# A change to a kernel

A Trainium2 kernel in raw Bass. Each change is traced through the code before it is run; then its result is given, and at the end why.

## The inputs

From the reference program:

~~~python
kernel_name = 'mk_flamingo_gated_d2_seqx_r4_f0cb65'
~~~

The reference program's inputs, by name, type and shape:

~~~text
x: float32 [16, 100, 256]
ctx_1024: float32 [16, 361, 256]
mask_Bx1xSxS2_bk1: bool [16, 1, 100, 361]
g_xattn: float32 [2]
g_ffn: float32 [2]
L0_xattn_Wq: float32 [256, 256]
L0_xattn_bq: float32 [256]
L0_xattn_Wk: float32 [256, 256]
L0_xattn_bk: float32 [256]
L0_xattn_Wv: float32 [256, 256]
L0_xattn_bv: float32 [256]
L0_xattn_Wo: float32 [256, 256]
L0_xattn_bo: float32 [256]
L0_ffn_W_gate_router: float32 [256, 8]
L0_ffn_expert_bias: float32 [8]
L0_ffn_Wg: float32 [8, 256, 192]
L0_ffn_Wu: float32 [8, 256, 192]
L0_ffn_Wd: float32 [8, 192, 256]
L0_ffn_Wg_s: float32 [256, 192]
L0_ffn_Wu_s: float32 [256, 192]
L0_ffn_Wd_s: float32 [192, 256]
L1_xattn_W_q: float32 [256, 256]
L1_xattn_W_k: float32 [256, 256]
L1_xattn_W_v: float32 [256, 256]
L1_xattn_W_o: float32 [256, 256]
L1_xattn_b_o: float32 [256]
L1_ffn_gate_W: float32 [8, 256]
L1_ffn_gate_b: float32 [8]
L1_ffn_wi_W: float32 [1024, 256]
L1_ffn_wi_b: float32 [1024]
L1_ffn_wo_W: float32 [256, 1024]
L1_ffn_wo_b: float32 [256]
L1_ffn_lora_A: float32 [8, 4, 256]
L1_ffn_lora_B: float32 [8, 1024, 4]
~~~

## The kernel

This version passes the check below. Parts that the changes do not touch are left out, as marked.

~~~python
import concourse.bass as bass
from concourse import mybir
from contextlib import ExitStack
F32 = mybir.dt.float32
F32R = mybir.dt.float32r
BF16 = mybir.dt.bfloat16
U8 = mybir.dt.uint8
U32 = mybir.dt.uint32
ALU = mybir.AluOpType
ACT = mybir.ActivationFunctionType
AX = mybir.AxisListType
B, S, S2, D, H = 16, 100, 361, 256, 16
HD = D // H
P = 128
KT = D // P
# ... lines 16 to 18 left out
GT = GB * S
NKT = -(-S2 // P)
KROWS = [min(P, S2 - t * P) for t in range(NKT)]
HQ = 4
NHG = H // HQ
SBANKS = (2, 3)
SBANKS0 = (2, 3, 0, 1)
Q3_AT = (7, 10)
QBANK = (0, 2, 6, 6)
E, F = 8, 192
FTOT = F + E * F
NFT0 = -(-F // P) + E * F // P
# ... lines 31 to 43 left out
def build(nc, io, out):
    ctx = ExitStack()
    with ctx:
        def sb(name, shape, dt=F32):
            return ctx.enter_context(nc.sbuf_tensor(name, shape, dt))
        def sem(name):
            return ctx.enter_context(nc.semaphore(name))
        def dram(name, shape, dt):
            return nc.dram_tensor(name, shape, dt, kind="Internal").ap()
        ps = ctx.enter_context(nc.psum_tensor("ps", [P, 8, 512], F32))
# ... lines 54 to 60 stand in the diff
        bo_b = [sb(f"bo_b{l}", [S, D]) for l in range(2)]
        gates = sb("gates", [P, 4])
        stat = sb("stat", [S, B, 6])
        mean_var = sb("mean_var", [S, B, 2])
        var_eps = sb("var_eps", [S, B])
        rstd = sb("rstd", [S, B])
        neg_half = sb("neg_half", [S, B])
        xn = sb("xn", [S, GB, D])
        xT = sb("xT", [P, KT, B * S])
# ... lines 70 to 74 left out
        s_started = sem("counts_started")
        s_ident = sem("ident_loaded")
        s_bias = sem("key_query_bias_loaded")
        s_const = sem("const_loaded")
        s_x = [sem(f"x_or_router_weights_loaded{g}") for g in range(NG)]
        s_wbc = s_x
        s_wa = [{n: sem(f"attn{l}_w{n}") for n in "kqvo"} for l in range(2)]
        s_wq = [sem(f"wq_scaled{l}") for l in range(2)]
        s_wf = [sem(f"ffn_weights{l}") for l in range(2)]
        s_setup = sem("setup_vec")
        s_gates = sem("gates_ready")
        s_wg = sem("router_and_gate_weights_loaded")
# ... lines 87 to 92 left out
        sn = {n: sem(f"norm_{n}") for n in ("stat", "mv", "veps", "rstd", "xn", "xnT", "xT")}
        sq = [{n: sem(f"q_{n}{u}") for n in ("ready", "q1", "rest1", "q2", "q3", "stored")} for u in range(2)]
        JQ = NG // 2
        AN = ("k_ready", "k1", "k_rest1", "k2", "k3", "v_ready", "v_copied", "bias", "biasT", "s_ready", "max",
              "mhi", "msplit", "mT", "mp", "sT", "exp", "pv", "o_copied", "oT", "rec", "on", "onv", "onT", "onT_copied", "wo",
              "addb", "x")
        sa = [{n: sem(f"a{l}_{n}") for n in AN if l == 0 or n not in ("bias", "biasT", "onv")} for l in range(2)]
# ... lines 100 to 105 stand in the diff
                                          "whi", "wlo", "xh", "xl", "hi", "lo")}
        s1 = {n: sem(f"f1_{n}") for n in ("lgT", "lg_copied", "lg", "rt", "rT", "rT_copied", "h_ready", "h", "y",
                                          "y_copied", "yT", "x", "whi", "wlo", "xh", "xl", "hi", "lo", "rTl")}
        s_ones = sem("ones_kept")
        s_rows = sem("stack_rows_restored")
        s_vones = sem("value_ones_restored")
        s_out = sem("out_stored")
        GA = E1 * R1 + E1
        T = {}
        def overlay(place, *groups):
            base, end = nc.sbuf_base, nc.sbuf_base
            for group in groups:
                with ExitStack() as scope:
                    for name, shape, dt in group:
                        T[name] = scope.enter_context(nc.sbuf_tensor(name, shape, dt))
                    end = max(end, nc.sbuf_base)
            ctx.enter_context(nc.sbuf_tensor(place, [P, (end - base) // 4], F32))
        def asb(name, shape, dt=F32):
            return ctx.enter_context(nc.sbuf_tensor(name, shape, dt))
# ... lines 125 to 139 left out
        overlay("stack_place",
# ... lines 141 to 149 left out
                + [("wih", [P, KT, F1], F32R), ("BTh", [E1 * R1, F1], F32R), ("woh", [P, NFT1, D], F32R),
                   ("rTh", [E1 * R1, B * S], F32R), ("rTl", [E1 * R1, B * S], F32R)])
        kp, kr, lgT, yT, prob, wbc, xh, xl = (T[n] for n in ("kp", "kr", "lgT", "yT", "prob", "wbc", "xh", "xl"))
        qr, qp, gu, hh, hlo, hhi, KS, QS, masku, maskTu, biasq, biasT = (
            [T[f"{n}{p}"] for p in range(2)]
            for n in ("qr", "qp", "gu", "hh", "hlo", "hhi", "KS", "QS", "masku", "maskTu", "biasq", "biasT"))
        V1 = [T[f"V1_{p}"] for p in range(2)]
        wT, wrT = T["wrT"][0:E, :], T["wrT"]
        Wg, Wu, Wd, Wgh, Wuh, Wdh, Wgl, Wul, Wdl = (T[f"W{n}{part}"] for part in ("", "h", "l") for n in "gud")
# ... lines 159 to 165 stand in the diff
        mp = asb("mp", [MROWS * H, S], BF16)
        ident_bf = asb("ident_bf", [P, P], BF16)
        rec = asb("rec", [S, H])
        Wr = asb("Wr", [P, KT, E])
        ebias = asb("ebias", [S, E])
        sc = asb("sc", [S, B, E])
        bsc = asb("bsc", [S, B, E])
        mx8 = asb("mx8", [S, B, 8])
        ix8 = asb("ix8", [S, B, 8], U32)
# ... lines 175 to 190 left out
        def keys(n):
            return KROWS[n]
        def tile_rows0(i):
            return F - P if i == 1 else P
        def scaled(i):
            return sum(1 + (t * P // F != (t * P + P - 1) // F) for t in range(i - 1))
# ... lines 197 to 206 stand in the diff
            def ctx_load(l, n, p, fresh):
                a, d = sa[l], sd
# ... lines 209 to 215 stand in the diff
                    sp.sem_inc(s_held, 1)
                sp.dma_start(masku[p][:, :], io["mask"][n]).then_inc(s_mask[p], 16)
                sp.dma_start(maskTu[p][:, :, :], io["maskT"][n]).then_inc(s_mask[p], 16)
            def k_store(l, n, p, idx):
                a, d = sa[l], sd
                if idx > 0 if isinstance(idx, int) else True:
                    for half in range(2):
                        sp.wait_ge(d["kload"][half][p], 32 * idx)
# ... lines 224 to 233 left out
            def k_load(l, n, p, idx, half, fresh):
                a, d = sa[l], sd
                if half == 0:
                    sp.wait_ge(d["kst"][p], 16 * len(KRUNS) * (idx + 1))
                    sp.sem_inc(s_held, 1)
                if not fresh:
                    sp.wait_ge(a["sT"], START + NKT * NHG * (n - 2) + NKT * NHG // 2 * (half + 1))
# ... lines 241 to 264 left out
            def small_vectors():
                sp.dma_start(bv_b[:, :], io["L0_xattn_bv"].partition_broadcast(S)).then_inc(s_const, 16)
                sp.dma_start(bo_b[0][:, :], io["L0_xattn_bo"].partition_broadcast(S)).then_inc(s_const, 16)
                sp.dma_start(bo_b[1][:, :], io["L1_xattn_b_o"].partition_broadcast(S)).then_inc(s_const, 16)
                sp.dma_start(gates[:, 0:2], io["g_xattn"].partition_broadcast(P)).then_inc(s_const, 16)
                sp.dma_start(gates[:, 2:4], io["g_ffn"].partition_broadcast(P)).then_inc(s_const, 16)
                sp.dma_start(iota8[:, :], io["iota8"].partition_broadcast(S)).then_inc(s_const, 16)
                sp.dma_start(ebias[:, :], io["L0_ffn_expert_bias"].partition_broadcast(S)).then_inc(s_const, 16)
                sp.dma_start(gb_b[:, :], io["L1_ffn_gate_b"].partition_broadcast(S)).then_inc(s_const, 16)
                sp.dma_start(wob[:, :], io["L1_ffn_wo_b"]).then_inc(s_const, 16)
            def ffn0_weights(j):
                if j == 0:
                    sp.dma_start(Wr[:, :, :], io["L0_ffn_W_gate_router"].rearrange("(k p) e -> p k e", p=P)).then_inc(s_wg, 16)
                w, sh, ro = ((Wg, "L0_ffn_Wg_s", "L0_ffn_Wg"), (Wu, "L0_ffn_Wu_s", "L0_ffn_Wu"))[j]
                loaded = (s_wg, s_wf[0])[j]
                sp.dma_start(w[:, :, 0:F], io[sh].rearrange("(k p) f -> p k f", p=P)).then_inc(loaded, 16)
                for k in range(KT):
                    sp.dma_start(w[:, k, F:FTOT].rearrange("p (e f) -> p e f", e=E),
                                 io[ro][:, k * P:(k + 1) * P].rearrange("e p f -> p e f")).then_inc(loaded, 16)
            def later_weights():
                ffn0_weights(1)
                sp.dma_start(Wd[:, 0, :], io["L0_ffn_Wd_s"][0:P]).then_inc(s_wf[0], 16)
                sp.dma_start(Wd[0:F - P, 1, :], io["L0_ffn_Wd_s"][P:F]).then_inc(s_wf[0], 16)
                sp.dma_start(Wd[:, 2:, :], io["L0_ffn_Wd"].rearrange("e f d -> (e f) d").rearrange("(t p) d -> p t d", p=P)).then_inc(s_wf[0], 16)
                for n in "kqvo":
                    sp.dma_start(w_attn[1][n][:, :, :], io[f"L1_xattn_W_{n}"].rearrange("(k p) n -> p k n", p=P)).then_inc(s_wa[1][n], 16)
                sp.dma_start(WgA[:, :, 0:E1 * R1], io["loraAT"].rearrange("(k p) n -> p k n", p=P)).then_inc(s_wf[1], 16)
                sp.dma_start(WgA[:, :, E1 * R1:GA], io["gateT"].rearrange("(k p) n -> p k n", p=P)).then_inc(s_wf[1], 16)
                sp.dma_start(wib[:, :], io["L1_ffn_wi_b"]).then_inc(s_wf[1], 16)
# ... lines 294 to 305 stand in the diff
                if l == 1:
                    sp.wait_ge(sa[0]["x"], START + B)
                ctx_load(l, 0, 0, True)
                if l == 0:
                    x_load()
                ctx_load(l, 1, 1, True)
                if l == 0:
# ... lines 313 to 316 left out
                    sp.wait_ge(s_setup, NSETUP)
                    sp.dma_start(KS[0][SROWS:KSROWS, :], KS[1][SROWS:KSROWS, :]).then_inc(s_rows, 16)
                    sp.dma_start(KS[0][0:SROWS, H * S2:], KS[1][0:SROWS, H * S2:]).then_inc(s_rows, 16)
                    sp.dma_start(scr_ones, KS[1][SROWS:KSROWS, :]).then_inc(s_ones, 16)
                    sp.dma_start(scr_pad, KS[1][0:SROWS, H * S2:]).then_inc(s_ones, 16)
                if l == 1:
                    sp.wait_ge(s0["y"], START + NFT0 * NG)
                    sp.wait_ge(s_ones, 32)
                    for p in range(2):
                        sp.dma_start(KS[p][SROWS:KSROWS, :], scr_ones).then_inc(s_rows, 16)
                        sp.dma_start(KS[p][0:SROWS, H * S2:], scr_pad).then_inc(s_rows, 16)
# ... lines 328 to 332 left out
                sp.wait_ge(sq[0]["stored"], START + 16 * NST * (l * JQ + 1))
# ... lines 334 to 380 left out
        def _(pool):
# ... lines 382 to 454 left out
            def scale_hidden(g):
                for i in range(2, NFT0):
# ... lines 457 to 465 left out
                    else:
                        half = F * (e + 1) - (i - 2) * P
# ... lines 468 to 482 left out
        def _(act):
# ... lines 484 to 487 left out
            act.dma_start(ident[:, :], io["ident"]).then_inc(s_ident, 16)
            act.dma_start(w0[1][:, :, :], io["L0_xattn_Wq"].rearrange("(k p) n -> p k n", p=P)).then_inc(s_wa[0]["q"], 16)
            act.dma_start(w0[2][:, :, :], io["L0_xattn_Wv"].rearrange("(k p) n -> p k n", p=P)).then_inc(s_wa[0]["v"], 16)
            act.dma_start(w0[3][:, :, :], io["L0_xattn_Wo"].rearrange("(k p) n -> p k n", p=P)).then_inc(s_wa[0]["o"], 16)
            act.wait_ge(s_started, 3)
            act.wait_ge(s_bias, 32)
            nc.scalar.activation(bq4[0][:, :], bq4[0][:, :], ACT.Copy, scale=SCALE).then_inc(s_wq[0], 1)
            def norm(p, g):
                act.wait_ge(sn["xnT"], START + GB + B * p + GB * (g + 1))
                bank = NBANKS[p][g]
                nc.scalar.activation(xT[:, :, g * GT:(g + 1) * GT], ps[:, bank:bank + KT, 0:GT], ACT.Copy).then_inc(sn["xT"], 1)
            def scale_q(l):
                act.wait_ge(s_wa[l]["q"], 16)
                nc.scalar.activation(w_attn[l]["q"][:, :, :], w_attn[l]["q"][:, :, :], ACT.Copy, scale=SCALE).then_inc(s_wq[l], 1)
# ... lines 502 to 509 left out
            def q_second(l, g):
                u, j = g % 2, g // 2
                q = sq[u]
                act.wait_ge(q["rest1"], START + KT * (l * JQ + j + 1))
                nc.scalar.activation(qp[u][:, 1, :, :], qr[u][:, :, :], ACT.Copy).then_inc(q["q2"], 1)
            def copy_logits(l, g):
# ... lines 516 to 521 stand in the diff
                    act.wait_ge(d["kst"][stored[0]], 16 * len(KRUNS) * stored[1])
                act.wait_ge(a["k_ready"], START + KT * n + m + 1)
                nc.scalar.activation(kp[:, 0, m, :], ps[:, 4 + m, 0:S2], ACT.Identity, bias=bk[l][:, m:m + 1]).then_inc(a["k1"], 1)
            def k_second(l, n):
                a = sa[l]
                act.wait_ge(a["k_rest1"], START + KT * (n + 1))
                nc.scalar.activation(kp[:, 1, :, :], kr[:, :, :], ACT.Copy).then_inc(a["k2"], 1)
            def v_copy(l, n, p, part):
                a = sa[l]
                act.wait_ge(a["v_ready"], START + 2 * n + part + 1)
                if part == 0:
                    nc.scalar.activation(V1[p][:, 0:2, :, 0:HD],
                                         ps[:, 4, :].rearrange("p (t h e) -> p t h e", t=2, h=H), ACT.Copy).then_inc(a["v_copied"], 1)
                else:
                    nc.scalar.activation(V1[p][0:KROWS[2], 2, :, 0:HD],
                                         ps[0:KROWS[2], 5, 0:D].rearrange("p (h e) -> p h e", h=H), ACT.Copy).then_inc(a["v_copied"], 1)
            def copy_o(l, b):
                a = sa[l]
                act.wait_ge(a["pv"], START + NHG * (b + 2))
                nc.scalar.activation(oT_sb[:, :], ps[:, 6, 0:HQ * S], ACT.Copy).then_inc(a["o_copied"], 1)
            def copy_on(l, b):
                a = sa[l]
                act.wait_ge(a["onT"], START + b + 1)
                nc.scalar.activation(onT[:, :, :], ps[:, 7, 0:KT * S], ACT.Copy).then_inc(a["onT_copied"], 1)
            def exps(l, b, hg, tiles):
                a = sa[l]
                if 0 in tiles:
                    act.wait_ge(a["pv"], START + NHG * b + hg + 1)
                for t in tiles:
                    c = hg * NKT + t
                    act.wait_ge(a["sT"], START + NKT * NHG * b + c + 1)
                    nc.scalar.activation(prob[0:KROWS[t], t, hg, :], ps[0:KROWS[t], c % 2, 0:HQ * S],
                                         ACT.Exp).then_inc(a["exp"], 1)
            def max_load(l, n, p, loaded, bank):
                a, d = sa[l], sd
# ... lines 557 to 559 left out
                nc.scalar.activation(mp[:, :], ps[0:MROWS * H, bank, 0:S], ACT.Copy).then_inc(a["mp"], 1)
                act.wait_ge(a["mp"], START + n + 1)
                act.dma_start(QS[p][SROWS:KSROWS, :, :], mp[:, :]).then_inc(d["mload"][p], 16)
# ... lines 563 to 572 stand in the diff
                        v_copy(l, b + 1, 1 - u, part)
                else:
                    high(ffn[l], *EARLY[l][1][:2])
                    norm(2 * l + 1, 0)
                exps(l, b, 2, range(NKT))
                if not has_b:
                    norm(2 * l + 1, 1)
# ... lines 580 to 593 stand in the diff
                    scale_q(l)
                k_second(l, 0)
                if l == 0:
                    norm(Q0, 0)
                    act.wait_ge(s_setup, NSETUP)
# ... lines 599 to 609 left out
                for m in range(KT):
                    k_first(l, 1, m, (0, l * IB + 1))
                k_second(l, 1)
# ... lines 613 to 616 left out
                if l == 0:
                    act.wait_ge(s_ident, 16)
                    nc.scalar.activation(ident_bf[:, :], ident[:, :], ACT.Copy).then_inc(s_gates, 1)
# ... lines 620 to 629 stand in the diff
                step(l, 1, 1, l * IB, True, True, True, True)
                with act.Fori(1, B // 2 - 2) as i:
                    for u in range(2):
                        step(l, 2 * i + u, u, i + l * IB, True, True, True, True)
# ... lines 634 to 652 left out
            def high(s, dst, src):
                nc.scalar.activation(dst, src, ACT.Copy).then_inc(s["whi"], 1)
            def tokens_high(s, g, ups, count):
                act.wait_ge(s[ups], START + count * g)
                nc.scalar.activation(xh[:, :, :], xT[:, :, bass.ds(g * GT, GT)], ACT.Copy).then_inc(s["xh"], 1)
# ... lines 658 to 663 left out
            def copy_router(part):
                g0, g1 = PARTS[part]
                act.wait_ge(s0["wT"], START + part + 1)
                nc.scalar.activation(wT[:, g0 * GT:g1 * GT].rearrange("e (g n) -> e g n", n=GT), ps[0:E, 4 + g0:4 + g1, 0:GT],
                                     ACT.Copy).then_inc(s0["wT_copied"], 1)
# ... lines 669 to 672 left out
            def hidden_high(i, g):
                rows = tile_rows0(i)
                act.wait_ge(s0["y"], START + NFT0 * g + max(i - 1, 0))
                if i < 2:
                    act.wait_ge(s0["gu"], START + NFT0 * g + i + 1)
                else:
                    act.wait_ge(s0["h"], START + scaled(NFT0 - 1) * g + scaled(i))
                nc.scalar.activation(hhi[i % 2][0:rows, :], hh[i % 2][0:rows, :], ACT.Copy).then_inc(s0["hi"], 1)
            def group0(g, first, last):
                for i in range(NFT0):
                    rows = tile_rows0(i)
                    act.wait_ge(s0["g"], START + NFT0 * g + i + 1)
                    act.wait_ge(s0["gu"], START + NFT0 * g + max(i - 1, 0))
                    nc.scalar.activation(sg[i % 2][0:rows, :], ps[0:rows, i % 2, 0:GT], ACT.Silu).then_inc(s0["silu"], 1)
                    if first and i == 1:
# ... lines 688 to 690 left out
                    if first and i == 5:
                        norm(F0, GE)
                    if first and i == 7:
                        copy_logits(0, GE)
                    if first and i == 8:
# ... lines 696 to 701 stand in the diff
                if not last:
                    tokens_high(s0, g + 1, "u", NFT0)
                act.wait_ge(s0["y"], START + NFT0 * (g + 1))
                nc.scalar.activation(yT[:, :, :], ps[:, 4:4 + KT, 0:GT], ACT.Copy).then_inc(s0["y_copied"], 1)
# ... lines 706 to 710 left out
            act.dma_start(wiT[:, :, :], io["wiT"].rearrange("(k p) n -> p k n", p=P)).then_inc(s_wf[1], 16)
            act.dma_start(woT[:, :, :], io["woT"].rearrange("(t p) n -> p t n", p=P)).then_inc(s_wf[1], 16)
            act.dma_start(BT[:, :], io["loraBT"]).then_inc(s_wf[1], 16)
            attn(1)
            high(s1, woh[:, :, :], woT[:, :, :])
            def copy_lora(part):
                g0, g1 = PARTS[part]
                act.wait_ge(s1["rT"], START + part + 1)
                nc.scalar.activation(rTh[:, g0 * GT:g1 * GT].rearrange("e (g n) -> e g n", n=GT), ps[0:E1 * R1, 4 + g0:4 + g1, 0:GT],
                                     ACT.Copy).then_inc(s1["rT_copied"], 1)
            copy_lora(0)
            def group1(g, first, last):
                for i in range(NFT1):
# ... lines 724 to 727 left out
                    nc.scalar.activation(hhi[i % 2][:, :], hh[i % 2][:, :], ACT.Copy).then_inc(s1["hi"], 1)
# ... lines 729 to 743 left out
            group1(NG - 1, False, True)
        @block.vector
        def _(dve):
# ... lines 747 to 752 stand in the diff
                nc.vector.bn_stats(stat[:, b, :], x_sb[:, b, :]).then_inc(sn["stat"], 1)
            def stats_end(p, b0, b1):
                dve.wait_ge(sn["stat"], START + B * p + b1)
                for b in range(b0, b1):
                    nc.vector.bn_aggr(mean_var[:, b, :], stat[:, b, :]).then_inc(sn["mv"], 1)
            def norm(p, g):
                dve.wait_ge(sn["rstd"], START + NG * p + g + 1)
                if p > 0:
                    dve.wait_ge((sa[0], s0, sa[1])[p - 1]["x"], START + GB * (g + 1))
                for t in range(GB):
                    b = g * GB + t
                    dve.wait_ge(sn["xnT"], START + B * p + b + 1)
                    nc.vector.tensor_scalar(xn[:, t, :], x_sb[:, b, :], mean_var[:, b, 0:1], rstd[:, b:b + 1],
                                            ALU.subtract, ALU.mult).then_inc(sn["xn"], 1)
            def q_rest(l, g):
# ... lines 768 to 770 left out
                for m in range(KT):
                    dve.wait_ge(q["q1"], START + KT * (l * JQ + j) + m + 1)
                    nc.vector.scalar_tensor_tensor(qr[u][:, m, :], ps[:, QBANK[g] + m, 0:GT], bq4[l][:, m:m + 1], qp[u][:, 0, m, :],
                                                   ALU.add, ALU.subtract).then_inc(q["rest1"], 1)
# ... lines 775 to 824 left out
            def lora_low(part):
                g0, g1 = PARTS[part]
                t = slice(g0 * GT, g1 * GT)
# ... lines 828 to 833 stand in the diff
                    dve.wait_ge(a["k3"], START + n)
                dve.wait_ge(a["k1"], START + KT * n + m + 1)
                nc.vector.scalar_tensor_tensor(kr[:, m, :], ps[:, 4 + m, 0:S2], bk[l][:, m:m + 1], kp[:, 0, m, :],
                                               ALU.add, ALU.subtract).then_inc(a["k_rest1"], 1)
            def maxima(l, n, p, h0, h1, banks):
                a = sa[l]
                if h0 == 0:
                    if l == 0:
                        dve.wait_ge(a["bias"], START + n + 1)
                        dve.sem_inc(s_held, 1)
                    dve.wait_ge(a["mT"], START + n)
                    dve.sem_inc(s_held, 1)
                for h in range(h0, h1):
                    if l == 0:
                        dve.wait_ge(a["s_ready"], START + H * n + h + 1)
                        dve.sem_inc(s_held, 1)
                        nc.vector.tensor_tensor_reduce(ps[0:S, banks[h % len(banks)], 0:S2], ps[0:S, banks[h % len(banks)], 0:S2], biasq[p][:, :], 1.0,
                                                       -3.0e38, ALU.add, ALU.max, mx[:, h:h + 1]).then_inc(a["max"], 1)
                    else:
                        dve.wait_ge(a["s_ready"], START + H * n + h + 1)
                        nc.vector.reduce_max(mx[:, h:h + 1], ps[0:S, banks[h % len(banks)], 0:S2], axis=AX.X).then_inc(a["max"], 1)
            def split_max(l, n):
                a = sa[l]
                dve.wait_ge(a["max"], START + H * (n + 1))
# ... lines 858 to 860 left out
                nc.vector.tensor_copy(mxs[:, 0:H], mxb[:, :]).then_inc(a["msplit"], 1)
                nc.vector.scalar_tensor_tensor(mxs[:, H:MROWS * H], mx[:, :], -1.0, mxb[:, :],
                                               ALU.mult, ALU.subtract).then_inc(a["msplit"], 1)
            def divide(l, b):
# ... lines 865 to 870 left out
                dst = on if l == 0 else onv
                nc.vector.tensor_tensor(dst[:, :].rearrange("q (h e) -> q h e", h=H), o[:, :, 0:HD],
                                        bc(rec[:, :].unsqueeze(2), [S, H, HD]), ALU.mult).then_inc(a["on"], 1)
# ... lines 874 to 876 left out
            def add_bias(l, b):
                a = sa[l]
                dve.wait_ge(a["wo"], START + b + 1)
                nc.vector.tensor_tensor(xb[:, :], ps[0:S, 7, D:2 * D], bo_b[l][:, :], ALU.add).then_inc(a["addb"], 1)
# ... lines 881 to 884 left out
                                               ALU.mult, ALU.add).then_inc(a["x"], 1)
                stats(2 * l + 1, b, a["x"], b + 1)
            def step(l, b, u, i, has_o, has_k, has_2, has_b):
# ... lines 888 to 898 stand in the diff
                    maxima(l, b + 1, 1 - u, 9, H, SBANKS)
                    split_max(l, b + 1)
# ... lines 901 to 911 stand in the diff
                    norm(Q0, 0)
                    norm(Q0, 1)
# ... lines 914 to 917 left out
                else:
                    for m in range(KT):
                        k_rest(l, 0, m)
                    q_rest(l, 0)
                    norm(Q1, GE)
                for m in range(KT):
                    k_rest(l, 1, m)
# ... lines 925 to 934 stand in the diff
                    dve.wait_ge(s_gates, 2)
                step(l, 0, 0, l * IB, False, True, True, True)
                step(l, 1, 1, l * IB, True, True, True, True)
                with dve.Fori(1, B // 2 - 2) as i:
                    for u in range(2):
                        step(l, 2 * i + u, u, i + l * IB, True, True, True, True)
# ... lines 941 to 994 left out
            def group0(g, first, last):
                for i in range(NFT0):
                    rows = tile_rows0(i)
                    dve.wait_ge(s0["silu"], START + NFT0 * g + i + 1)
                    dve.wait_ge(s0["u"], START + NFT0 * g + i + 1)
                    if i < 2:
                        dve.wait_ge(s0["y"], START + NFT0 * g)
                        dst = hh[i % 2]
                    else:
                        dve.wait_ge(s0["h"], START + scaled(NFT0 - 1) * g + scaled(max(i - 2, 1)))
                        dst = gu[i % 2]
                    nc.vector.tensor_tensor(dst[0:rows, :], ps[0:rows, 2 + i % 2, 0:GT], sg[i % 2][0:rows, :],
                                            ALU.mult).then_inc(s0["gu"], 1)
                    if first and i == 0:
                        for j, (wrows, t) in enumerate(((P, slice(0, 1)), (F - P, slice(1, 2)), (P, slice(2, NFT0)))):
                            low(s0, 2 * KT + j + 1, Wdl[0:wrows, t, :], Wd[0:wrows, t, :], Wdh[0:wrows, t, :])
                    if i > 0:
                        hidden_low(s0, i - 1, NFT0 * g, tile_rows0(i - 1))
                    if first and i == 3:
# ... lines 1014 to 1019 stand in the diff
                if not last:
                    tokens_low(s0, g + 1)
# ... lines 1022 to 1034 left out
            def group1(g, first, last):
# ... lines 1036 to 1041 left out
                if first:
                    lora_low(1)
                if not last:
# ... lines 1045 to 1047 left out
            with dve.Fori(1, NG - 1) as g:
                group1(g, False, False)
            group1(NG - 1, False, True)
# ... lines 1051 to 1056 stand in the diff
                if before:
                    pe.wait_ge(sn["xT"], START + NG * p + before[-1] + 1)
                for t in range(GB):
                    pe.wait_ge(sn["xn"], START + B * p + GB * g + t + 1)
# ... lines 1061 to 1063 left out
                    x.then_inc(sn["xnT"], 1)
            def project_q(l, g, m):
                q = sq[g % 2]
                if m == 0:
                    pe.wait_ge(sn["xT"], START + NG * 2 * l + (g + 1 if g < 1 + l else NG))
                    if g == 3:
                        pe.wait_ge(sq[0]["rest1"], START + KT * JQ * (l + 1))
# ... lines 1071 to 1074 left out
            def logits(l, g):
# ... lines 1076 to 1080 left out
                pe.wait_ge(sn["xT"], START + NG * (2 * l + 1) + g + 1)
# ... lines 1082 to 1085 left out
                for k in range(KT):
                    x = mm(ps[0:n, LBANK[g], 0:GT], w[:, k, :], xT[:, k, g * GT:(g + 1) * GT], start=k == 0, stop=k == KT - 1)
                x.then_inc(s["lgT"], 1)
            def turn_logits(l, part):
                s, n = ((s0, E), (s1, GA))[l]
                g0, g1 = PARTS[part]
                pe.wait_ge(s["lg_copied"], START + g1)
                for b in range(g0 * GB, g1 * GB):
# ... lines 1094 to 1120 stand in the diff
                a = sa[l]
                if not isinstance(n, int) or H * n + h >= len(banks):
                    pe.wait_ge(a["max"], START + H * n + h + 1 - len(banks))
                mm(ps[0:S, banks[h % len(banks)], 0:S2], QS[p][0:SROWS, h, :], KS[p][0:SROWS, h * S2:(h + 1) * S2],
                   start=True, stop=True).then_inc(a["s_ready"], 1)
            def turn_max(l, n, done, bank):
# ... lines 1127 to 1131 left out
                nc.tensor.transpose(ps[0:MROWS * H, bank, 0:S], mxs[:, :], ident[0:S, 0:S]).then_inc(a["mT"], 1)
            def score_T(l, b, p, hg, t):
                a = sa[l]
                c = hg * NKT + t
                pe.wait_ge(a["exp"], START + NKT * NHG * b + c + 1)
                dst = ps[:, c % 2, 0:HQ * S]
                if l == 0:
                    rows = KROWS[t]
# ... lines 1140 to 1176 left out
            def step(l, b, u, i, has_o, has_k, has_2, has_b):
                a, d = sa[l], sd
                def next_score(h):
                    if has_b:
                        if h % HH == 0:
                            pe.wait_ge(d["kload"][h // HH][1 - u], 32 * (i + u + 1))
                        score(l, b + 1, 1 - u, h, SBANKS)
                next_score(0)
# ... lines 1185 to 1190 stand in the diff
                    pe.wait_ge(a["biasT"], START + b + 1)
# ... lines 1192 to 1197 stand in the diff
                    next_score(4 + t)
                    score_T(l, b, u, 1, t)
                weigh(l, b, u, 0)
# ... lines 1201 to 1203 left out
                if not has_b:
# ... lines 1205 to 1216 left out
                if not has_b:
# ... lines 1218 to 1220 left out
                for t in range(NKT):
                    score_T(l, b, u, 3, t)
                    if t == 1 and has_b:
                        turn_max(l, b + 1, b, 7)
# ... lines 1225 to 1242 stand in the diff
                def queries(g):
                    for m in range(KT):
                        project_q(l, g, m)
                if l == 0:
                    pe.wait_ge(s_setup, NSETUP)
                    norm(Q0, 0)
                    values()
# ... lines 1250 to 1252 left out
                if l == 0:
                    norm(Q0, 2)
                    norm(Q0, 3)
# ... lines 1256 to 1267 stand in the diff
                pe.sem_inc(sa[l]["exp"], 2)
                pe.sem_inc(sa[l]["pv"], NHG)
                for half in range(2):
                    pe.wait_ge(sd["kload"][half][0], 32 * (l * IB + 1))
                for h in range(H):
                    score(l, 0, 0, h, SBANKS0)
# ... lines 1274 to 1276 left out
                for u in range(2):
                    pe.wait_ge(sq[u]["rest1"], START + KT * JQ * (l + 1))
# ... lines 1279 to 1308 left out
            pe.sem_inc(sn["xnT"], GB)
            pe.wait_ge(s_ident, 16)
            attn(0)
            def spread_weights(part):
                g0, g1 = PARTS[part]
                pe.wait_ge(s0["rt"], START + 12 * (part + 1))
# ... lines 1315 to 1324 stand in the diff
                    pe.wait_ge(s0["xl"], START + g + 1)
                pe.wait_ge(s0["silu"], START + NFT0 * g + max(i - 1, 0))
                for k in range(KT):
                    x = split_mm(ps[:, i % 2, 0:GT], (Wgh[:, k, cols], Wgl[:, k, cols]), (xh[:, k, :], xl[:, k, :]),
                                 k == 0, k == KT - 1)
                x.then_inc(s0["g"], 1)
                pe.wait_ge(s0["gu"], START + NFT0 * g + max(i - 1, 0))
                for k in range(KT):
                    x = split_mm(ps[:, 2 + i % 2, 0:GT], (Wuh[:, k, cols], Wul[:, k, cols]), (xh[:, k, :], xl[:, k, :]),
                                 k == 0, k == KT - 1)
                x.then_inc(s0["u"], 1)
            def down0(i, g):
                rows = tile_rows0(i)
                if i == 0:
                    pe.wait_ge(s0["y_copied"], START + g)
                pe.wait_ge(s0["lo"], START + NFT0 * g + i + 1)
                for m in range(KT):
                    cols = slice(m * P, (m + 1) * P)
# ... lines 1343 to 1387 left out
            def up1(i, g):
                cols = slice(i * P, (i + 1) * P)
# ... lines 1390 to 1394 left out
            def lora1(i, g):
                cols, tok = slice(i * P, (i + 1) * P), bass.ds(g * GT, GT)
                split_mm(ps[:, i % 2, 0:GT], (BTh[:, cols], BTl[:, cols]), (rTh[:, tok], rTl[:, tok]),
                         False, True).then_inc(s1["h_ready"], 1)
            def down1(i, g):
# ... lines 1400 to 1402 left out
                for m in range(KT):
                    cols = slice(m * P, (m + 1) * P)
# ... lines 1405 to 1443 left out
def kernel(**inputs):
# ... lines 1445 to 1460 left out
    rows = np.zeros((B, NKT * P, S), mask.dtype)
# ... lines 1462 to 1470 left out
    arrays, io = {}, {}
    for n, v in lay.items():
        v = np.ascontiguousarray(v)
        arrays[f"in_{n}"] = v
        io[n] = nc.dram_tensor(f"in_{n}", v.shape, mybir.dt.from_np(v.dtype), kind="ExternalInput").ap()
# ... lines 1476 to 1479 left out
~~~

## The check

Each version is built for the chip and then run in the instruction-level simulator with its race detector on. The run must end, and the outputs must be finite and agree with the reference within bounds. A version can fail by a data race, a semaphore race, a deadlock, NaN or inf, wrong values, a read of memory that it has not written, or a refusal by the build. The simulator fills memory that was never written with NaN and refuses most reads of bytes that still belong to an earlier tile.

## Change 1, to the kernel above

~~~diff
--- before.py
+++ after.py
@@ -54,7 +54,7 @@
         x_sb = sb("x_sb", [S, B, D])
         ident = sb("ident", [P, P])
         iota8 = sb("iota8", [S, E])
-        w_attn = [{n: sb(f"w{n}{l}", [P, KT, D]) for n in "qkvo"} for l in range(2)]
+        w_attn = [{n: sb(f"w{n}{l}", [P, KT, D]) for n in "qo"} for l in range(2)]
         bq4 = [sb(f"bq4_{l}", [P, KT]) for l in range(2)]
         bk = [sb(f"bk_{l}", [P, KT]) for l in range(2)]
         bv_b = sb("bv_b", [S, D])
@@ -100,6 +100,7 @@
         sd = {n: [sem(f"a_{n}{p}") for p in range(2)] for n in ("ctx", "kst", "mload")}
         sd["kload"] = [[sem(f"a_kload{half}{p}") for p in range(2)] for half in range(2)]
         s_mask = [sem(f"mask_loaded{p}") for p in range(2)]
+        sc_hi, sc_lo = sem("context_hi"), sem("context_lo")
         IB = B // 2
         s0 = {n: sem(f"f0_{n}") for n in ("lgT", "lg_copied", "lg", "sc", "rt", "wT", "wT_copied", "w_stored",
                                           "g", "u", "silu", "gu", "h", "y", "y_copied", "yT", "x",
@@ -159,7 +160,18 @@
         wiT, woT, BT, wih, woh, BTh, wil, wol, BTl = (
             T[n] for n in ("wiT", "woT", "BT", "wih", "woh", "BTh", "wil", "wol", "BTl"))
         rTh, rTl, oT_sb, on, onv, onT, xb = (T[n] for n in ("rTh", "rTl", "oT_sb", "on", "onv", "onT", "xb"))
-        cT = [asb(f"cT{p}", [P, KT, S2]) for p in range(2)]
+        overlay("context_place",
+                [(f"cT{p}", [P, KT, NKT * P], F32) for p in range(2)]
+                + [(f"w{n}{l}", [P, KT, D], F32) for l in range(2) for n in "kv"],
+                [(f"cTl{p}", [P, KT, NKT * P], F32R) for p in range(2)]
+                + [(f"w{n}l{l}", [P, KT, D], F32R) for l in range(2) for n in "kv"])
+        cT, cTl = ([T[f"{n}{p}"] for p in range(2)] for n in ("cT", "cTl"))
+        cTh = [asb(f"cTh{p}", [P, KT, NKT * P], F32R) for p in range(2)]
+        wkvh = {n: asb(f"w{n}h", [P, KT, D], F32R) for n in "kv"}
+        wkvl = [{n: T[f"w{n}l{l}"] for n in "kv"} for l in range(2)]
+        for l in range(2):
+            for n in "kv":
+                w_attn[l][n] = T[f"w{n}{l}"]
         mx = asb("mx", [S, H])
         mxb = asb("mxb", [S, H], BF16)
         mxs = asb("mxs", [S, MROWS * H])
@@ -197,10 +209,15 @@
         def tile_col0(i):
             return i * P if i < 2 else F + (i - 2) * P
         NCONST = 16 * 9
-        NSETUP = 7
+        NSETUP = 9
         s_held = sem("held_waits")
         START = 1
-        COUNTED = [v for d in (sn, *sq, sa[0], s0, sa[1], s1) for v in d.values()]
+        def part_of(l, what):
+            return START + l * (B + 2) + ({"k": 1, "v": 3}[what] if isinstance(what, str) else
+                                          2 if isinstance(what, int) and what == 0 else what + 3)
+        def ctx_width(l, n):
+            return NKT * P if l == 0 and isinstance(n, int) and n < 2 else S2
+        COUNTED = [sc_hi, sc_lo] + [v for d in (sn, *sq, sa[0], s0, sa[1], s1) for v in d.values()]
         block = ctx.enter_context(nc.Block())
         @block.sync
         def _(sp):
@@ -209,7 +226,7 @@
                 if not fresh:
                     sp.wait_ge(a["v_ready"], START + 2 * (n - 1))
                     sp.sem_inc(s_held, 1)
-                sp.dma_start(cT[p][:, :, :], io["ctxT"][n]).then_inc(d["ctx"][p], 16)
+                sp.dma_start(cT[p][:, :, 0:S2], io["ctxT"][n]).then_inc(d["ctx"][p], 16)
             def mask_load(n, p, fresh):
                 if not fresh:
                     sp.wait_ge(sa[0]["biasT"], START + n - 1)
@@ -294,12 +311,11 @@
             def step(l, b, u, i, has_ctx, has_k):
                 if has_k:
                     k_store(l, b + 2, u, i + 1)
-                if has_ctx:
-                    ctx_load(l, b + 3, 1 - u, False)
-                if has_k:
                     for half in range(2):
                         k_load(l, b + 2, u, i + 1, half, False)
                         q_load(l, b + 2, u, half)
+                        if half == 0 and has_ctx:
+                            ctx_load(l, b + 3, 1 - u, False)
                 if l == 0 and has_ctx:
                     mask_load(b + 3, 1 - u, False)
             def attn(l):
@@ -516,6 +532,18 @@
                 s, n = ffn[l], (E, GA)[l]
                 act.wait_ge(s["lgT"], START + g + 1)
                 nc.scalar.activation(lgT[0:n, g * GT:(g + 1) * GT], ps[0:n, LBANK[g], 0:GT], ACT.Copy).then_inc(s["lg_copied"], 1)
+            def ctx_high(l, n, p, idx):
+                act.wait_ge(sd["ctx"][p], 16 * (idx + 1))
+                c = ctx_width(l, n)
+                nc.scalar.activation(cTh[p][:, :, 0:c], cT[p][:, :, 0:c], ACT.Copy).then_inc(sc_hi, 1)
+            def kv_high(l, n):
+                act.wait_ge(s_wa[l][n], 16)
+                nc.scalar.activation(wkvh[n][:, :, :], w_attn[l][n][:, :, :], ACT.Copy).then_inc(sc_hi, 1)
+            def split_first(l):
+                kv_high(l, "k")
+                ctx_high(l, 0, 0, l * IB)
+                kv_high(l, "v")
+                ctx_high(l, 1, 1, l * IB)
             def k_first(l, n, m, stored):
                 a, d = sa[l], sd
                 if m == 0 and stored is not None:
@@ -563,10 +591,15 @@
             def step(l, b, u, i, has_o, has_k, has_2, has_b):
                 exps(l, b, 0, (0,))
                 if has_2:
-                    k_second(l, b + 2)
-                exps(l, b, 0, (1, 2))
+                    k_first(l, b + 2, 0, (1 - u, i + 1 + u))
+                exps(l, b, 0, (1,))
+                if has_2:
+                    k_first(l, b + 2, 1, None)
+                exps(l, b, 0, (2,))
                 if has_o:
                     copy_on(l, b - 1)
+                if has_2:
+                    k_second(l, b + 2)
                 exps(l, b, 1, range(NKT))
                 if has_b:
                     for part in range(2):
@@ -580,14 +613,15 @@
                 exps(l, b, 3, range(NKT))
                 if has_b:
                     max_load(l, b + 1, 1 - u, (u, i + 1), 7)
-                if has_k:
-                    k_first(l, b + 3, 0, (u, i + 2))
                 copy_o(l, b)
                 if has_k:
-                    k_first(l, b + 3, 1, None)
+                    ctx_high(l, b + 3, 1 - u, i + 1 + u)
             def attn(l):
                 if l == 1:
                     act.wait_ge(s0["w_stored"], START + 32)
+                if l == 0:
+                    act.wait_ge(s_setup, NSETUP)
+                    split_first(0)
                 for m in range(KT):
                     k_first(l, 0, m, (1, IB) if l else None)
                 if l == 0:
@@ -620,10 +654,9 @@
                     act.wait_ge(s_const, NCONST)
                     nc.scalar.activation(gates[:, :], gates[:, :], ACT.Tanh).then_inc(s_gates, 1)
                 q_first(l, 2)
-                for m in range(KT):
-                    k_first(l, 2, m, (1, l * IB + 1))
                 q_second(l, 2)
                 max_load(l, 0, 0, (1, IB) if l else None, 0)
+                ctx_high(l, 2, 0, l * IB + 1)
                 q_first(l, 3)
                 q_second(l, 3)
                 step(l, 0, 0, l * IB, False, True, True, True)
@@ -696,6 +729,8 @@
                         scores(1)
                     if first and i == 12:
                         copy_router(1)
+                    if last and i == NFT0 - 2:
+                        split_first(1)
                     if last and i - 1 in NORM_AT:
                         norm(Q1, NORM_AT.index(i - 1))
                 hidden_high(NFT0 - 1, g)
@@ -747,6 +782,8 @@
             nc.vector.memset(bq4[1][:, :], 0.0).then_inc(s_setup, 1)
             nc.vector.memset(bk[1][:, :], 0.0).then_inc(s_setup, 1)
             nc.vector.memset(ps[:, 6, :], 0.0).then_inc(s_setup, 1)
+            for p in range(2):
+                nc.vector.memset(cT[p][:, :, S2:], 0.0).then_inc(s_setup, 1)
             def stats(p, b, done, count):
                 dve.wait_ge(done, START + count)
                 dve.sem_inc(s_held, 1)
@@ -828,6 +865,19 @@
                 dve.wait_ge(s1["rT_copied"], START + part + 1)
                 nc.vector.tensor_tensor(rTl[:, t].rearrange("e (g n) -> e g n", n=GT), ps[0:E1 * R1, 4 + g0:4 + g1, 0:GT],
                                         rTh[:, t].bitcast(F32).rearrange("e (g n) -> e g n", n=GT), ALU.subtract).then_inc(s1["rTl"], 1)
+            def ctx_low(l, n, p):
+                dve.wait_ge(sc_hi, part_of(l, n))
+                c = ctx_width(l, n)
+                nc.vector.tensor_tensor(cTl[p][:, :, 0:c], cT[p][:, :, 0:c], cTh[p][:, :, 0:c].bitcast(F32), ALU.subtract).then_inc(sc_lo, 1)
+            def kv_low(l, n):
+                dve.wait_ge(sc_hi, part_of(l, n))
+                nc.vector.tensor_tensor(wkvl[l][n][:, :, :], w_attn[l][n][:, :, :], wkvh[n][:, :, :].bitcast(F32),
+                                        ALU.subtract).then_inc(sc_lo, 1)
+            def split_first(l):
+                kv_low(l, "k")
+                ctx_low(l, 0, 0)
+                kv_low(l, "v")
+                ctx_low(l, 1, 1)
             def k_rest(l, n, m):
                 a = sa[l]
                 if m == 0:
@@ -888,11 +938,15 @@
                 if has_b:
                     maxima(l, b + 1, 1 - u, 0, 2, SBANKS)
                 if has_2:
-                    k_rest(l, b + 2, 1)
+                    k_rest(l, b + 2, 0)
                 if has_o:
                     divide(l, b - 1)
                 if has_b:
-                    maxima(l, b + 1, 1 - u, 2, 9, SBANKS)
+                    maxima(l, b + 1, 1 - u, 2, 4, SBANKS)
+                if has_2:
+                    k_rest(l, b + 2, 1)
+                if has_b:
+                    maxima(l, b + 1, 1 - u, 4, 9, SBANKS)
                 if has_o:
                     add_bias(l, b - 1)
                 if has_b:
@@ -901,11 +955,12 @@
                 if has_o:
                     add_attention(l, b - 1)
                 if has_k:
-                    k_rest(l, b + 3, 0)
+                    ctx_low(l, b + 3, 1 - u)
             def attn(l):
                 if l == 0:
                     stats_x(0)
                     stats_x(1)
+                    split_first(0)
                     stats_x(2)
                     for m in range(KT):
                         k_rest(l, 0, m)
@@ -925,10 +980,9 @@
                 q_rest(l, 1)
                 maxima(l, 0, 0, 0, 3, SBANKS0)
                 q_rest(l, 2)
-                maxima(l, 0, 0, 3, 8, SBANKS0)
-                k_rest(l, 2, 0)
-                maxima(l, 0, 0, 8, H, SBANKS0)
+                maxima(l, 0, 0, 3, H, SBANKS0)
                 split_max(l, 0)
+                ctx_low(l, 2, 0)
                 q_rest(l, 3)
                 if l == 0:
                     dve.wait_ge(s_const, NCONST)
@@ -1014,6 +1068,8 @@
                         norm(F0, GE)
                     if first and i == 9:
                         route(1)
+                    if last and i == NFT0 - 2:
+                        split_first(1)
                     if last and i + 1 in NORM_AT:
                         norm(Q1, NORM_AT.index(i + 1))
                 hidden_low(s0, NFT0 - 1, NFT0 * g, P)
@@ -1051,6 +1107,10 @@
         @block.tensor
         def _(pe):
             mm = nc.tensor.matmul
+            def split_mm(dst, w_parts, x_parts, first, last):
+                for j, (wp, xp) in enumerate(((0, 0), (0, 1), (1, 0))):
+                    x = mm(dst, w_parts[wp], x_parts[xp], start=first and j == 0, stop=last and j == 2)
+                return x
             def norm(p, g):
                 banks = NBANKS[p]
                 before = [j for j in range(g) if banks[j] == banks[g]]
@@ -1094,27 +1154,28 @@
                     c = (b - g0 * GB) * n
                     x = nc.tensor.transpose(ps[0:S, 6 + part, c:c + n], lgT[0:n, b * S:(b + 1) * S], ident[0:n, 0:n])
                 x.then_inc(s["lg"], 1)
-            def project_k(l, n, p, idx, m):
-                a, d = sa[l], sd
+            def project_k(l, n, p, m):
+                a = sa[l]
                 if m == 0:
-                    pe.wait_ge(d["ctx"][p], 16 * (idx + 1))
+                    pe.wait_ge(sc_lo, part_of(l, n))
                 if isinstance(n, int) and n == 2:
                     pe.wait_ge(a["k_rest1"], START + KT + m + 1)
                 elif not isinstance(n, int) or n > 2:
                     pe.wait_ge(a["v_copied"], START + 2 * (n - 2) + m + 1)
                 elif n == 1:
                     pe.wait_ge(a["v_copied"], START + m + 1)
+                cols = slice(m * P, (m + 1) * P)
                 for k in range(KT):
-                    x = mm(ps[:, 4 + m, 0:S2], w_attn[l]["k"][:, k, m * P:(m + 1) * P], cT[p][:, k, :],
-                           start=k == 0, stop=k == KT - 1)
+                    x = split_mm(ps[:, 4 + m, 0:S2 + S2 % 2], (wkvh["k"][:, k, cols], wkvl[l]["k"][:, k, cols]),
+                                 (cTh[p][:, k, 0:S2 + S2 % 2], cTl[p][:, k, 0:S2 + S2 % 2]), k == 0, k == KT - 1)
                 x.then_inc(a["k_ready"], 1)
             def project_v(l, n, p, t, k, last_k):
                 a = sa[l]
                 if t != 1 and k == 0:
                     pe.wait_ge(a["k_rest1"], START + KT * last_k + t // 2 + 1)
-                dst = ps[0:KROWS[t], 4 + t // 2, (t % 2) * D:(t % 2 + 1) * D]
-                x = mm(dst, cT[p][:, k, t * P:t * P + KROWS[t]], w_attn[l]["v"][:, k, :],
-                       start=k == 0, stop=k == KT - 1)
+                rows = slice(t * P, (t + 1) * P)
+                x = split_mm(ps[:, 4 + t // 2, (t % 2) * D:(t % 2 + 1) * D], (cTh[p][:, k, rows], cTl[p][:, k, rows]),
+                             (wkvh["v"][:, k, :], wkvl[l]["v"][:, k, :]), k == 0, k == KT - 1)
                 if t > 0 and k == KT - 1:
                     x.then_inc(a["v_ready"], 1)
             def score(l, n, p, h, banks):
@@ -1185,6 +1246,8 @@
                 next_score(1)
                 if has_o:
                     turn_o(l, b - 1, b)
+                if has_2:
+                    project_k(l, b + 2, u, 0)
                 next_score(2)
                 next_score(3)
                 if l == 0:
@@ -1192,6 +1255,8 @@
                 pe.wait_ge(d["mload"][u], 16 * (i + 1))
                 for t in range(NKT):
                     score_T(l, b, u, 0, t)
+                    if t == 1 and has_2:
+                        project_k(l, b + 2, u, 1)
                 if has_o:
                     turn_on(l, b - 1)
                 for t in range(NKT):
@@ -1225,18 +1290,13 @@
                 if not has_b:
                     norm(2 * l + 1, 2)
                     logits(l, 1)
-                if has_k:
-                    project_k(l, b + 3, 1 - u, i + 1 + u, 0)
                 weigh(l, b, u, 2)
                 weigh(l, b, u, 3)
-                if has_k:
-                    project_k(l, b + 3, 1 - u, i + 1 + u, 1)
             def attn(l):
-                pe.wait_ge(s_wa[l]["k"], 16)
                 for m in range(KT):
-                    project_k(l, 0, 0, l * IB, m)
+                    project_k(l, 0, 0, m)
                 def values():
-                    pe.wait_ge(s_wa[l]["v"], 16)
+                    pe.wait_ge(sc_lo, part_of(l, "v"))
                     for t in range(NKT):
                         for k in range(KT):
                             project_v(l, 0, 0, t, k, 0)
@@ -1256,12 +1316,10 @@
                 else:
                     values()
                 for m in range(KT):
-                    project_k(l, 1, 1, l * IB, m)
+                    project_k(l, 1, 1, m)
                 queries(1)
                 if l == 1:
                     norm(Q1, GE)
-                for m in range(KT):
-                    project_k(l, 2, 0, 1 + l * IB, m)
                 queries(2)
                 pe.wait_ge(s_wa[l]["o"], 16)
                 pe.wait_ge(sq[1]["rest1"], START + KT * (l * JQ + 1))
@@ -1315,10 +1373,6 @@
                 for b in range(g0 * GB, g1 * GB):
                     x = nc.tensor.transpose(ps[0:E, 4 + b // GB, (b % GB) * S:(b % GB + 1) * S], wtok[:, b, :], ident[0:S, 0:S])
                 x.then_inc(s0["wT"], 1)
-            def split_mm(dst, w_parts, x_parts, first, last):
-                for j, (wp, xp) in enumerate(((0, 0), (0, 1), (1, 0))):
-                    x = mm(dst, w_parts[wp], x_parts[xp], start=first and j == 0, stop=last and j == 2)
-                return x
             def up0(i, g):
                 cols = slice(tile_col0(i), tile_col0(i) + P)
                 if i == 0:
~~~

### Trace

1. Hunks in order.
 - `w_attn` keeps only q and o at first. Semaphores `sc_hi`, `sc_lo` are added.
 - `overlay("context_place", ...)`: F32 `cT0/1` and `wk/wv`, with F32R `cTl0/1` and `w*l*` on the same bytes. `cTh`, `wkvh` are new.
 - `NSETUP` goes from 7 to 9. `part_of`, `ctx_width` are added, and `COUNTED` grows.
 - SP: `ctx_load` writes `0:S2` and moves after the first half of `k_load`/`q_load`.
 - ACT: `ctx_high`, `kv_high`, `split_first`; `k_first(b+3)` becomes `k_first(b+2)`, and `k_second` moves after `copy_on`.
 - DVE: two memsets, `ctx_low`, `kv_low`, `split_first`; both `k_rest(b+2)` now fall in step b.
 - PE: `split_mm` moves up; `project_k` and `project_v` use split operands in banks 4 and 5; `project_k(b+2)` runs inside step b.

2. Do the overlay groups line up? Each `cT` takes 2*384*4 = 3072 B and each weight 2*256*4 = 2048 B. Both groups list p0, p1, then l0 k, v, l1 k, v. So `cTl[p]` lies exactly on `cT[p]` and `wkvl[l][n]` on `w_attn[l][n]`; the subtraction is elementwise in place with equal shapes. The place is 14336 B. Context and key/value storage goes from 5776+8192 = 13968 to 14336+6144+4096 = 24576 B, a growth of 10608 B. The total cannot be formed, because the other allocations are left out.

3. Who writes the padding? `S2` is 361, and PE reads columns to 362 for keys and to 384 for values. `nc.vector.memset(cT[p][:, :, S2:], 0.0)` fills 361..383 of both buffers. ACT reads 384 columns only after `act.wait_ge(s_setup, NSETUP)`; seven earlier increments plus two give 9. For layer 0, n=0 and n=1, `ctx_width` is 384, so both `cTh` and `cTl` get zero padding under their own names. Later loads and splits touch `0:361` only, so the zeros remain, through layer 1 too. No unwritten byte is read.

4. `part_of` counts. Both engines run k, ctx0, v, ctx1, ctx2, then n: START plus 1, 2, 3, 4, 5, n+3. For n=15 that is 18 = B+2, the layer stride. `project_k(0)` waits for 2, which includes the k weights; `values` waits for 3. A symbolic n falls to `what + 3`. Each semaphore has one incrementing engine after START, issuing in queue order. The waits are exact.

5. DMA counts in `ctx_high(l, b+3, 1-u, i+1+u)`. For b=0: n=3, p=1, its second load, idx 1, wait 32. For b=1: n=4, p=0, third load, idx 2, wait 48. The prologue's n=2 uses `l * IB + 1`. For layer 1, n=0 waits 16*9. All agree with one load per parity per two samples.

6. Can a load or split overwrite operands still in use? `ctx_load` of n waits `v_ready` START+2*(n-1), meaning the values of n-2 are finished. The key products of n-2 come earlier on PE, and the Trainium skill says matmuls complete in program order. ACT overwrites `cTh[p]` only after that DMA's semaphore, and DVE overwrites `cT` only after `sc_hi`. PE waits on `sc_lo`, whose DVE increments follow a wait on `sc_hi`, so both parts are covered. For layer 1 the loads wait for `sa[0]["x"]` START+B. `wkvh` is rewritten after ACT has waited for every layer 0 `k_ready` and `v_ready`. Ordered.

7. Banks 4 and 5. In step b, `project_k(b+2, m)` waits `v_copied` START+2*b+m+1, the copy of sample b's values, made in step b-1. At b=0, n=2 waits `k_rest1` START+KT+m+1, sample 1's last reader. Then `project_v(b+1)` waits on `k_rest1` of `last_k`; the old order also had k(b+2) ahead of v(b+1), so the unchanged argument fits, though its call is left out. `k_rest` follows `k1`, so ACT and DVE do not read together. Each product starts with `start` on its first part only, and the three parts accumulate.

8. Does `kp` survive until stored? `k_first(b+2, 0, (1-u, i+1+u))`: b=0 waits for p=1, count 1 (sample 1); b=1 for p=0, count 2 (samples 0, 2). Right.

9. Deadlock in step b? PE runs scores 0, 1, `turn_o`, k0, scores 2, 3. Score 3 needs two maxima; DVE makes those before `k_rest(0)`. PE then issues `score_T(0,0)`, so ACT's first `exps` and `k_first(0)` proceed, and DVE passes `k_rest(0)` to `divide`. `score_T(0,1)` and k1 need only the seeded `exp` count and the old value copy. `score_T(0,2)` needs exp 0, done. `turn_on` needs `divide`, done. ACT's `copy_on` then passes; `k_second` needs `k_rest(1)`, which needs maxima 2 and 3, whose scores are already issued. Exp 3, for `score_T(1,2)`, comes after. No cycle among these three.

10. Does the moved `ctx_load` close a cycle? SP in step b waits for k(b+2) parts, `sT` START+12b+6, then `v_ready` of b+1. ACT asks for that context only at the step's end, after `copy_o`. PE needs the second half of the next K only in step b+1. `has_ctx` (b ≤ 12) lies inside `has_k` (b ≤ 13), so no load is lost.

11. Could Pool close a cycle, now that `k_second` follows `copy_on`? Pool's body is left out. `on` and `add_bias` are DVE code; the three hidden lines after `on` hold whatever produces `onv`. Nothing printed puts Pool between `divide` and `turn_on`.

12. Prologues. ACT runs `max_load(0)`, `ctx_high(2)`, `q_first(3)`; DVE runs `split_max`, `ctx_low(2)`, `q_rest(3)`: consistent. `split_first(1)` at `i == NFT0 - 2` depends only on weight and context DMAs; SP issues those contexts ahead of its wait for `s0["y"]` START+NFT0*NG. PE needs nothing from the split before attention 1.

13. Operands: 362 and 256 F32R columns fit one 2 KiB bank. Hi and lo are written as F32R by ACT and DVE, the lo as in `rTl`. Three products drop only lo times lo, a small term.

14. Weighing: no fault follows from printed lines. The riskiest access is the in-place `cTl` write over `cT`, closed by `dve.wait_ge(sc_hi, part_of(l, n))` and the `v_ready` wait before reload. What remains is the unseen SBUF total and Pool order. The forecast is a pass.

Verdict before the run: it passes the check (chance of passing: 75 in 100).

### Result

The version passed the check.

## Why change 1 passed

A near version read memory that it had not written, or went out of bounds:

~~~text
RuntimeError: Attempt to read data for sbuf tensor cT0 (id: 98) accessed memory that's potentially conflicting with
  - cTl0 (line 121, 
~~~

From that version to this one:

~~~diff
--- before.py
+++ after.py
@@ -216,4 +216,6 @@
             return START + l * (B + 2) + ({"k": 1, "v": 3}[what] if isinstance(what, str) else
                                           2 if isinstance(what, int) and what == 0 else what + 3)
+        def ctx_width(l, n):
+            return NKT * P if l == 0 and isinstance(n, int) and n < 2 else S2
         COUNTED = [sc_hi, sc_lo] + [v for d in (sn, *sq, sa[0], s0, sa[1], s1) for v in d.values()]
         block = ctx.enter_context(nc.Block())
@@ -533,5 +535,6 @@
             def ctx_high(l, n, p, idx):
                 act.wait_ge(sd["ctx"][p], 16 * (idx + 1))
-                nc.scalar.activation(cTh[p][:, :, :], cT[p][:, :, :], ACT.Copy).then_inc(sc_hi, 1)
+                c = ctx_width(l, n)
+                nc.scalar.activation(cTh[p][:, :, 0:c], cT[p][:, :, 0:c], ACT.Copy).then_inc(sc_hi, 1)
             def kv_high(l, n):
                 act.wait_ge(s_wa[l][n], 16)
@@ -865,5 +868,6 @@
             def ctx_low(l, n, p):
                 dve.wait_ge(sc_hi, part_of(l, n))
-                nc.vector.tensor_tensor(cTl[p][:, :, :], cT[p][:, :, :], cTh[p][:, :, :].bitcast(F32), ALU.subtract).then_inc(sc_lo, 1)
+                c = ctx_width(l, n)
+                nc.vector.tensor_tensor(cTl[p][:, :, 0:c], cT[p][:, :, 0:c], cTh[p][:, :, 0:c].bitcast(F32), ALU.subtract).then_inc(sc_lo, 1)
             def kv_low(l, n):
                 dve.wait_ge(sc_hi, part_of(l, n))
~~~

The easiest place to break is the padding, columns 361 to 383. `cTl0` lies on the bytes of `cT0`, so the first `ctx_low(0, 0, 0)` leaves the tail written as `cTl0`. The reload `cT[p][:, :, 0:S2]` rewrites only 361 columns under the name `cT0`. A later full-width read would therefore meet a tail that still belongs to `cTl0`.

`return NKT * P if l == 0 and isinstance(n, int) and n < 2 else S2` prevents this. Only the first use of each buffer reads 384 columns, after the memset wrote the tail as `cT`. Every later split reads `0:S2`. PE still reads 384 columns for values, but through `cTh` and `cTl`, whose tails stay zero under those names.

The near version had `cT[p][:, :, :]` in `ctx_high` and `ctx_low`, and the simulator refused a read of `cT0` as conflicting with `cTl0`. The message does not print the instruction; likely it is `ctx_high` of sample 2, the first full-width re-read of `cT0`. The deciding rule, that the simulator refuses most reads of bytes that still belong to another tensor, comes from the check and the message. Those bytes would hold zero minus zero, so harm on a chip is unlikely (not run).

The trace in hindsight. The forecast was right. Step 3 decided it: "Later loads and splits touch `0:361` only". It followed the zeros' value and names but did not say that a full-width re-read would be refused because the tail belongs to `cTl`; step 14 ranked the in-place write instead of the width. Step 2's SBUF total, step 7's `last_k`, step 10's `has_ctx` and `has_k` bounds and step 11's Pool order rested on left-out lines. The pass settles, for the build and simulator, that space suffices and no deadlock arises; it settles nothing about a chip.

To carry over. When a split is written in place under a second tensor name and a reload covers only part of the buffer, check that each later read under the first name stays within the reloaded columns.
